# Bank-7 post-attention pipeline: one shared step counter replaced by per-stage semaphores, with batches interleaved in new slot tables

A Trainium2 kernel in raw Bass, reviewed for correctness before it was run.

## The reference

~~~python
import numpy as np
import jax
import jax.numpy as jnp
def _softmax(x, axis=-1):
    return jax.nn.softmax(x, axis=axis)
def _gelu(x):
    return jax.nn.gelu(x, approximate=True)
def _silu(x):
    return jax.nn.silu(x)
def _sigmoid(x):
    return jax.nn.sigmoid(x)
def _layernorm(x, axis=-1, eps=1e-05):
    m = jnp.mean(x, axis=axis, keepdims=True)
    v = jnp.var(x, axis=axis, keepdims=True)
    return (x - m) / jnp.sqrt(v + eps)
def _scatter_add(tgt, idx, src, axis=0):
    return tgt.at[idx].add(src)
def _segment_sum(src, seg, n):
    return jax.ops.segment_sum(src, seg, n)
kernel_name = 'mk_audio_tower_d1_tok_audfeat256_r4_fd8a9b'
def setup_inputs(seed: int=0):
    np.random.seed(seed)
    _w = jnp.asarray
    def _rec_inputs():
        import jax
        import jax.numpy as jnp
        _rk = jax.random.key(seed)
        x = 7.22013e-05 + 1.00017 * jax.random.normal(jax.random.fold_in(_rk, 1), (4, 750, 64), jnp.float32)
        return x
    x = _rec_inputs()
    def _L0_tok_setup():
        import jax, jax.numpy as jnp
        import numpy as np
        WIN = 9
        key = jax.random.key(seed)
        ks = jax.random.split(key, 4)
        N, L, C, U = (8, 1024, 64, 64)
        x = jax.random.normal(ks[0], (N, L, C), dtype=jnp.float32)
        W_qry = jax.random.normal(ks[1], (C, U), dtype=jnp.float32) * 0.05
        W_key = jax.random.normal(ks[2], (C, U), dtype=jnp.float32) * 0.05
        v = jax.random.normal(ks[3], (U,), dtype=jnp.float32) * 0.05
        b = jnp.zeros((U,), dtype=jnp.float32)
        return {'x': x, 'W_qry': W_qry, 'W_key': W_key, 'v': v, 'b': b}
    _L0_tok_all = _L0_tok_setup()
    _L0_tok_in = {k: v for k, v in _L0_tok_all.items() if k in ('W_qry', 'W_key', 'v', 'b')}
    del _L0_tok_all
    def _L0_attn_setup():
        import jax, jax.numpy as jnp
        import numpy as np
        SEQ_LEN = 512
        EMBED_DIM = 64
        BATCH = 8
        LN_EPS = 1e-05
        def _layernorm(x, g, b):
            mu = jnp.mean(x, axis=-1, keepdims=True)
            var = jnp.mean(jnp.square(x - mu), axis=-1, keepdims=True)
            return (x - mu) * jax.lax.rsqrt(var + LN_EPS) * g + b
        key = jax.random.key(seed)
        ks = jax.random.split(key, 8)
        C = EMBED_DIM
        x = jax.random.normal(ks[0], (BATCH, SEQ_LEN, C), dtype=jnp.float32)
        qkv_w = jax.random.normal(ks[1], (C, 3 * C), dtype=jnp.float32) * 0.02
        qkv_b = jnp.zeros((3 * C,), dtype=jnp.float32)
        proj_w = jax.random.normal(ks[2], (C, C), dtype=jnp.float32) * 0.02
        proj_b = jnp.zeros((C,), dtype=jnp.float32)
        ln1_g = jnp.ones((C,), dtype=jnp.float32)
        ln1_b = jnp.zeros((C,), dtype=jnp.float32)
        ln2_g = jnp.ones((C,), dtype=jnp.float32)
        ln2_b = jnp.zeros((C,), dtype=jnp.float32)
        bias_table = jax.random.truncated_normal(ks[3], -2.0, 2.0, (2 * SEQ_LEN - 1,), dtype=jnp.float32) * 0.02
        scale = jnp.asarray(1.0 / np.sqrt(C), dtype=jnp.float32)
        return {'x': x, 'ln1_g': ln1_g, 'ln1_b': ln1_b, 'qkv_w': qkv_w, 'qkv_b': qkv_b, 'bias_table': bias_table, 'scale': scale, 'proj_w': proj_w, 'proj_b': proj_b, 'ln2_g': ln2_g, 'ln2_b': ln2_b}
    _L0_attn_all = _L0_attn_setup()
    _L0_attn_in = {k: v for k, v in _L0_attn_all.items() if k in ('ln1_g', 'ln1_b', 'qkv_w', 'qkv_b', 'bias_table', 'scale', 'proj_w', 'proj_b', 'ln2_g', 'ln2_b')}
    del _L0_attn_all
    def _L0_ffn_setup():
        import jax, jax.numpy as jnp
        import numpy as np
        B, T, D, H, E = (16, 1024, 64, 128, 8)
        key = jax.random.key(seed)
        ks = jax.random.split(key, 5)
        x = jax.random.normal(ks[0], (B, T, D), dtype=jnp.float32)
        gate_w = jax.random.normal(ks[1], (D, E), dtype=jnp.float32) * 0.02
        gate_b = jnp.zeros((E,), dtype=jnp.float32)
        W1 = jax.random.normal(ks[2], (E, D, H), dtype=jnp.float32) * 0.02
        b1 = jnp.zeros((E, H), dtype=jnp.float32)
        W2 = jax.random.normal(ks[3], (E, H, D), dtype=jnp.float32) * 0.02
        b2 = jnp.zeros((E, D), dtype=jnp.float32)
        return {'x': x, 'gate_w': gate_w, 'gate_b': gate_b, 'W1': W1, 'b1': b1, 'W2': W2, 'b2': b2}
    _L0_ffn_all = _L0_ffn_setup()
    _L0_ffn_in = {k: v for k, v in _L0_ffn_all.items() if k in ('gate_w', 'gate_b', 'W1', 'b1', 'W2', 'b2')}
    del _L0_ffn_all
    return {'x': x, 'L0_tok_W_qry': _L0_tok_in['W_qry'], 'L0_tok_W_key': _L0_tok_in['W_key'], 'L0_tok_v': _L0_tok_in['v'], 'L0_tok_b': _L0_tok_in['b'], 'L0_attn_ln1_g': _L0_attn_in['ln1_g'], 'L0_attn_ln1_b': _L0_attn_in['ln1_b'], 'L0_attn_qkv_w': _L0_attn_in['qkv_w'], 'L0_attn_qkv_b': _L0_attn_in['qkv_b'], 'L0_attn_bias_table': _L0_attn_in['bias_table'], 'L0_attn_scale': _L0_attn_in['scale'], 'L0_attn_proj_w': _L0_attn_in['proj_w'], 'L0_attn_proj_b': _L0_attn_in['proj_b'], 'L0_attn_ln2_g': _L0_attn_in['ln2_g'], 'L0_attn_ln2_b': _L0_attn_in['ln2_b'], 'L0_ffn_gate_w': _L0_ffn_in['gate_w'], 'L0_ffn_gate_b': _L0_ffn_in['gate_b'], 'L0_ffn_W1': _L0_ffn_in['W1'], 'L0_ffn_b1': _L0_ffn_in['b1'], 'L0_ffn_W2': _L0_ffn_in['W2'], 'L0_ffn_b2': _L0_ffn_in['b2']}
def reference(x, L0_tok_W_qry, L0_tok_W_key, L0_tok_v, L0_tok_b, L0_attn_ln1_g, L0_attn_ln1_b, L0_attn_qkv_w, L0_attn_qkv_b, L0_attn_bias_table, L0_attn_scale, L0_attn_proj_w, L0_attn_proj_b, L0_attn_ln2_g, L0_attn_ln2_b, L0_ffn_gate_w, L0_ffn_gate_b, L0_ffn_W1, L0_ffn_b1, L0_ffn_W2, L0_ffn_b2):
    import jax
    import jax.numpy as jnp
    def _L0_tok_ref(x, W_qry, W_key, v, b):
        import jax, jax.numpy as jnp
        import numpy as np
        WIN = 9
        N, L, C = x.shape
        n_w = L - WIN + 1
        idx = jnp.arange(n_w)[:, None] + jnp.arange(WIN)[None, :]
        x_win = x[:, idx]
        x_ctr = x[:, WIN // 2:WIN // 2 + n_w]
        key = jnp.einsum('nwsc,cu->nwsu', x_win, W_key)
        qry = jnp.einsum('nwc,cu->nwu', x_ctr, W_qry)
        score = jnp.einsum('nwsu,u->nws', jnp.tanh(qry[:, :, None, :] + key + b), v)
        weight = jax.nn.softmax(score, axis=2)
        out = jnp.einsum('nwsc,nws->nwc', x_win, weight)
        return out
    def _L0_attn_ref(x, ln1_g, ln1_b, qkv_w, qkv_b, bias_table, scale, proj_w, proj_b, ln2_g, ln2_b):
        import jax, jax.numpy as jnp
        import numpy as np
        SEQ_LEN = 512
        EMBED_DIM = 64
        BATCH = 8
        LN_EPS = 1e-05
        def _layernorm(x, g, b):
            mu = jnp.mean(x, axis=-1, keepdims=True)
            var = jnp.mean(jnp.square(x - mu), axis=-1, keepdims=True)
            return (x - mu) * jax.lax.rsqrt(var + LN_EPS) * g + b
        B, N, C = x.shape
        h = _layernorm(x, ln1_g, ln1_b)
        qkv = h @ qkv_w + qkv_b
        q, k, v = jnp.split(qkv, 3, axis=-1)
        coords = jnp.arange(N)
        rel_idx = coords[None, :] - coords[:, None] + (N - 1)
        rel_bias = bias_table[rel_idx]
        attn = jnp.einsum('bnc,bmc->bnm', q, k) + rel_bias
        attn = jax.nn.softmax(attn, axis=-1) * scale
        out = jnp.einsum('bnm,bmc->bnc', attn, v)
        out = out @ proj_w + proj_b
        out = _layernorm(out, ln2_g, ln2_b)
        return out
    def _L0_ffn_ref(x, gate_w, gate_b, W1, b1, W2, b2):
        import jax, jax.numpy as jnp
        import numpy as np
        B, T, D, H, E = (16, 1024, 64, 128, 8)
        Bb, Tt, Dd = x.shape
        Ee = gate_w.shape[1]
        xf = x.reshape(-1, Dd)
        N = xf.shape[0]
        logits = xf @ gate_w + gate_b
        probs = jax.nn.softmax(logits, axis=-1)
        top2_vals, top2_idx = jax.lax.top_k(probs, 2)
        cw = jnp.zeros((N, Ee), dtype=xf.dtype).at[jnp.arange(N)[:, None], top2_idx].add(top2_vals)
        def step(acc, params):
            w1, bb1, w2, bb2, we = params
            h = jax.nn.gelu(xf @ w1 + bb1, approximate=False)
            y = h @ w2 + bb2
            return (acc + we[:, None] * y, None)
        out, _ = jax.lax.scan(step, jnp.zeros_like(xf), (W1, b1, W2, b2, cw.T))
        return out.reshape(Bb, Tt, Dd)
    h = _L0_tok_ref(x, L0_tok_W_qry, L0_tok_W_key, L0_tok_v, L0_tok_b)
    h = h + _L0_attn_ref(_layernorm(h, axis=-1), L0_attn_ln1_g, L0_attn_ln1_b, L0_attn_qkv_w, L0_attn_qkv_b, L0_attn_bias_table, L0_attn_scale, L0_attn_proj_w, L0_attn_proj_b, L0_attn_ln2_g, L0_attn_ln2_b)
    h = h + _L0_ffn_ref(_layernorm(h, axis=-1), L0_ffn_gate_w, L0_ffn_gate_b, L0_ffn_W1, L0_ffn_b1, L0_ffn_W2, L0_ffn_b2)
    return h
_drawn_inputs = setup_inputs
def setup_inputs(seed=0):
    import zlib
    import numpy as np
    out = dict(_drawn_inputs(seed))
    spreads = {'L0_tok_b': (0.0, 0.8),
     'L0_attn_ln1_g': (1.0, 0.6),
     'L0_attn_ln1_b': (0.0, 0.8),
     'L0_attn_qkv_b': (0.0, 0.41),
     'L0_attn_proj_b': (0.0, 0.1),
     'L0_attn_ln2_g': (1.0, 0.2),
     'L0_attn_ln2_b': (0.0, 0.1),
     'L0_ffn_gate_b': (0.0, 0.8),
     'L0_ffn_b1': (0.0, 0.8),
     'L0_ffn_b2': (0.0, 0.468)}
    factors = {'L0_tok_W_qry': 7.075,
     'L0_attn_qkv_w': 8.0,
     'L0_attn_bias_table': 8.0,
     'L0_attn_proj_w': 3.091,
     'L0_ffn_gate_w': 4.712,
     'L0_ffn_W1': 8.0,
     'L0_ffn_W2': 8.0}
    for name, (base, spread) in spreads.items():
        noise = np.random.default_rng([zlib.crc32(name.encode()), seed]).standard_normal(out[name].shape)
        drawn = base * np.exp(spread * noise) if base else spread * noise
        out[name] = jnp.asarray(drawn.astype(out[name].dtype))
    for name, factor in factors.items():
        out[name] = (out[name] * factor).astype(out[name].dtype)
    return out
~~~

## The kernel before

This version passed the check below.

Parts that the change does not touch are left out, as marked.

~~~python
from contextlib import ExitStack
import concourse.bass as bass
from concourse import mybir
ALU = mybir.AluOpType
ACT = mybir.ActivationFunctionType
AX = mybir.AxisListType
F32 = mybir.dt.float32
F32R = mybir.dt.float32r
B, L, C = 4, 750, 64
WIN = 9
NW = L - WIN + 1
P = 14 * WIN
NT = -(-NW // P)
NP = NT * P
HALF = NP // 2
TAIL = WIN - 1
GROUPS = NP // WIN + 1
TW = GROUPS * WIN
QKW = 776
H, E = 128, 8
EPS = 1e-5
BIG = 3.0e38
TABLE = 1023
EDGE = 96
NE = P - EDGE
LO = 32
RC = 3
MH = NW // 2
LEAD = 2 * NW - 2 - (TABLE - 1)
ZW = (NT - 1) * P + NW
GROUPS_T = P // WIN + 1
EXT = ZW + P
def at_least(eng, sem, value):
    if isinstance(value, int) and value <= 0:
        return
    eng.wait_ge(sem, value)
def by_slot(*batches):
    slots = {}
    for b, parts in enumerate(batches):
# ... lines 40 to 42 left out
def audio_tower(nc, xrow, xcol, w_qry, w_key, tok_v, tok_b, ln1_g, ln1_b, qkv_w, qkv_b, rtable, scale,
                proj_w, proj_b, ln2_g, ln2_b, gate_w, gate_b, w1, b1, w2, b2, out):
    with ExitStack() as ctx:
        def sb(name, shape, dt=F32):
            return ctx.enter_context(nc.sbuf_tensor(name, shape, dt))
        def sem(name):
            return ctx.enter_context(nc.semaphore(name))
        ps = ctx.enter_context(nc.psum_tensor("ps", [128, 8, 512], F32))
        table_ext = nc.dram_tensor("table_ext", (EXT,), F32)
# ... lines 52 to 120 left out
        pick_f = sc[0:LO + E, :, :].rearrange("p a m -> p (a m)")[:, 0:E * H].rearrange("p (e h) -> p e h", e=E)
        nS = hS
        flat = "p a r n -> p (a r n)"
        ts_f, th_f, tl_f = ts.ap().rearrange(flat), th.ap().rearrange(flat), tl.ap().rearrange(flat)
        cwS = tl_f[0:LO + E, 0:B * NP]
        qH = th_f[:, 0:B * NP].rearrange("p (b n) -> p b n", b=B)
        qL = [(tl_f if b < 2 else th_f)[:, (B + b % 2) * NP:(B + b % 2 + 1) * NP] for b in range(B)]
        RG, RH = 5, 6
        ge = ts_f[:, 0:RG * HALF].rearrange("p (k n) -> p k n", k=RG)
# ... lines 130 to 134 left out
        HI_DVE = (2, 5)
        x_in = [sem("x_in0"), sem("x_in1")]
        xrow_in, tokw_in, attw_in, ffnw_in = sem("xrow_in"), sem("tokw_in"), sem("attw_in"), sem("ffnw_in")
        ext_out, hankel_in, stored = sem("ext_out"), sem("hankel_in"), sem("stored")
        pad_set, blank_set, ident_set, const_set, edge_set, mask_step, b2_blank = (
            sem("pad_set"), sem("blank_set"), sem("ident_set"), sem("const_set"), sem("edge_set"),
            sem("mask_step"), sem("b2_blank"))
        prep_dve, prep_mm, prep_act, prep_pool = sem("prep_dve"), sem("prep_mm"), sem("prep_act"), sem("prep_pool")
        qk_mm, k_ev, q_ev = sem("qk_mm"), sem("k_ev"), sem("q_ev")
        sum_dve, sum_pool, tanh_h, tanh_f, tl_dve, tl_pool, f_mm = (
            sem("sum_dve"), sem("sum_pool"), sem("tanh_h"), sem("tanh_f"), sem("tl_dve"), sem("tl_pool"),
            sem("f_mm"))
        smax_chain, shifted, wexp, aw_done = sem("smax_chain"), sem("shifted"), sem("wexp"), sem("aw_done")
        f_copied, fT_mm, h0_off, s2_pow, s3_pow, s2_done, v9_blank = (
            sem("f_copied"), sem("fT_mm"), sem("h0_off"), sem("s2_pow"), sem("s3_pow"), sem("s2_done"),
            sem("v9_blank"))
        n1_even, n1_odd = sem("n1_even"), sem("n1_odd")
        awT_mm, awT_ev, tok_mm, ln1_chain, h0_out, ln1_var, ln1_pow, n1_done = (
            sem("awT_mm"), sem("awT_ev"), sem("tok_mm"), sem("ln1_chain"), sem("h0_out"), sem("ln1_var"),
            sem("ln1_pow"), sem("n1_done"))
        hT_mm, hS_h, hS_l, k_mm, kS_h, kS_l, v_mm, v_h, v_l = (
            sem("hT_mm"), sem("hS_h"), sem("hS_l"), sem("k_mm"), sem("kS_h"), sem("kS_l"), sem("v_mm"),
            sem("v_h"), sem("v_l"))
        q_mm, q_h, q_l, s_mm, s_max, p_done = (sem("q_mm"), sem("q_h"), sem("q_l"), sem("s_mm"),
                                               sem("s_max"), sem("p_done"))
        pT_mm, pT_hi, pT_lo, pv_mm = sem("pT_mm"), sem("pT_hi"), sem("pT_lo"), sem("pv_mm")
        rinv_done, o_read, o_bias, var2, h1_done, var3, n3_done = (
            sem("rinv_done"), sem("o_read"), sem("o_bias"), sem("var2"), sem("h1_done"), sem("var3"),
            sem("n3_done"))
        pool_chain, post_dve, post_mm, nS_h, nS_l, lg_shift, lg_exp, cw_done, cw_h, cw_l, base_done = (
            sem("pool_chain"), sem("post_dve"), sem("post_mm"), sem("nS_h"), sem("nS_l"), sem("lg_shift"),
            sem("lg_exp"), sem("cw_done"), sem("cw_h"), sem("cw_l"), sem("base_done"))
        up_mm, cb_mm, gelu_done, gw_done, gh_act, gh_dve, gl_pool, gl_dve, down_mm = (
            sem("up_mm"), sem("cb_mm"), sem("gelu_done"), sem("gw_done"), sem("gh_act"), sem("gh_dve"),
            sem("gl_pool"), sem("gl_dve"), sem("down_mm"))
        y_copied, yT_mm, y_add, y_sum = sem("y_copied"), sem("yT_mm"), sem("y_add"), sem("y_sum")
        TOKW, ATTW, FFNW = 8 * 16, 12 * 16, 13 * 16
        REST = L - (NT - 1) * P
        KCH = 2 * (WIN // RC)
        KC = 2 * B * E
        block = ctx.enter_context(nc.Block())
        S0 = B * NT
        def x(*slots):
            return tuple(S0 + n for n in slots)
        PE_POST = by_slot((14, 15, 16, 21, 22, 23), x(0, 1, 2, 9, 10, 11), x(14, 15, 17, 25, 26, 28),
                          x(30, 32, 34, 42, 43, 45))
        ACT_POST = by_slot((14, 15, 17, 21, 22), x(1, 2, 4, 10, 11), x(15, 16, 19, 26, 27),
                           x(31, 33, 36, 43, 44, 12, 13, 14, 25, 26, 27))
        DVE_POST = by_slot((7, 7, 7, 8, 8, 11, 11, 12, 12, 12, 15, 16, 17, 17, 17) + (18,) * 4 + (19,) * 4 + (20,) * 4
                           + (21,) * 4 + (22, 23, 23),
                           (13, 13, 13, 14, 14, 17, 17, 17, 18, 18) + x(1, 2, 3, 3, 3, 4, 4, 5, 5, 5, 6, 6, 6, 7, 7, 7,
                                                                       8, 8, 8, 9, 9, 10, 11, 12),
                           (20, 20, 20, 21, 21) + x(0, 0, 1, 1, 1, 15, 16, 18, 18, 18, 19, 20, 20, 20, 21, 21, 21,
                                                            22, 22, 22, 23, 23, 24, 24, 25, 25, 26, 27, 29),
                           x(5, 6, 7, 8, 9, 19, 20, 20, 21, 21, 31, 33, 35, 35, 35, 36, 37, 37, 37, 38, 38, 38,
                             39, 39, 39, 40, 40, 41, 41, 42, 42, 43, 44, 46))
        POOL_POST = by_slot((), (), (0, 0, 0, 0) + x(2, 2, 4, 6), x(1, 10, 10, 16, 23))
        def halves(bank, rows=128):
            return ps[0:rows, bank:bank + 2, 0:HALF]
        def cols(t):
            return t.rearrange("p (h n) -> p h n", h=2)
        def n_dve(k):
            return k // E * len(HI_DVE) + sum(e < k % E for e in HI_DVE)
        @block.sync
        def _(sp):
            def col(t):
                return t.rearrange("(c a) -> c a", a=1)
            sp.wait_ge(pad_set, 1)
            sp.dma_start(xT[:, 0, 0:L], xcol[0]).then_inc(x_in[0], 16)
            sp.wait_ge(blank_set, 1)
            for hf in range(2):
                rows = slice(C * hf, C * hf + C)
# ... lines 207 to 231 left out
            sp.dma_start(table_ext.ap()[LEAD + TABLE:EXT], rtable[0:rest]).then_inc(ext_out, 16)
            for dst, src, n in ((projb, proj_b, C), (g2b, ln2_g, C), (b2b, ln2_b, C), (gateb, gate_b, E)):
                sp.dma_start(dst[:, 0, :], bass.AP(src.tensor, 0, [[0, P], [1, n]])).then_inc(ffnw_in, 16)
            sp.wait_ge(ext_out, 48)
# ... lines 236 to 260 left out
        RP = RC - 1
        @block.gpsimd
        def _(pool):
# ... lines 264 to 268 left out
            nc.gpsimd.memset(pick_f, 0.0).then_inc(mask_step, 1)
            pool.wait_ge(mask_step, 3)
            nc.gpsimd.affine_select(out=ident[:, :], in_=ident[:, :], compare_op=ALU.not_equal, fill=1.0, base=0,
                                    pattern=[[-1, 128]], channel_multiplier=1).then_inc(ident_set, 1)
# ... lines 273 to 275 left out
            nc.gpsimd.affine_select(out=pick_f, in_=pick_f, compare_op=ALU.not_equal, fill=1.0, base=0,
                                    pattern=[[-1, E], [0, H]], channel_multiplier=1).then_inc(mask_step, 1)
            pool.wait_ge(mask_step, 4)
            nc.gpsimd.affine_select(out=bandf, in_=bandf, compare_op=ALU.is_ge, fill=0.0, base=TAIL,
                                    pattern=[[-1, GROUPS_T * WIN]], channel_multiplier=1)
# ... lines 281 to 284 left out
            nc.gpsimd.memset(half_neg[:, :], -0.5).then_inc(const_set, 1)
            pool.wait_ge(mask_step, 5)
            nc.gpsimd.tensor_copy(picker[:, :, :], pick_f).then_inc(prep_pool, 1)
            for k in range(KCH + 1):
                if k < KCH:
                    j = k // (WIN // RC)
                    pool.wait_ge(k_ev, j + 1)
                    pool.wait_ge(q_ev, j + 1)
                    if k >= 2:
                        pool.wait_ge(tl_dve, RP * (k - 1))
                        pool.wait_ge(tl_pool, k - 1)
                    add_window(nc.gpsimd, k, RP).then_inc(sum_pool, 1)
                if k >= 1:
                    pool.wait_ge(tanh_f, k)
                    pool.wait_ge(tanh_h, k)
                    at_least(pool, f_mm, k - 2)
                    low_part(nc.gpsimd, k - 1, RP).then_inc(tl_pool, 1)
            def split(hi, lo, src, after=None):
                nc.gpsimd.tensor_copy(hi, src).then_inc(prep_pool, 1)
                n[0] += 1
                pool.wait_ge(prep_pool, n[0])
                nc.gpsimd.tensor_tensor(lo, src, f32(hi), ALU.subtract)
            n = [1]
            pool.wait_ge(const_set, 1)
            for j in range(2):
                pool.wait_ge(ln1_var, j + 1)
                nc.gpsimd.tensor_tensor(ln[:, 5, :], ln[:, 4, :], half_neg[:, :], ALU.pow).then_inc(ln1_pow, 1)
                pool.wait_ge(ln1_pow, 2 * j + 1)
                nc.gpsimd.tensor_tensor(ln[:, 6, :], ln[:, 0, :], ln[:, 5, :], ALU.mult).then_inc(ln1_pow, 1)
                if j == 0:
                    pool.wait_ge(ffnw_in, FFNW)
                    split(gate_h[:, :], gate_l[:, :], gatew[:, :])
                    split(b2_h[:, :], b2_l[:, :], b2s[:, :])
# ... lines 318 to 320 left out
            nc.gpsimd.memset(f32(cwS[:, :]), 0.0).then_inc(prep_pool, 1)
            pool.wait_ge(n1_even, 2)
            pool.wait_ge(n1_odd, 2)
            for b in range(B):
                nc.gpsimd.tensor_tensor(h0[:, b, :, :], h0[:, b, :, :], b2b[:, :, :].to_broadcast([P, NT, C]),
                                        ALU.add).then_inc(h0_off, 1)
            pool.wait_ge(h0_off, B)
            links = [0]
            def link(ins):
                links[0] += 1
                ins.then_inc(pool_chain, 1)
                pool.wait_ge(pool_chain, links[0])
            def post(b, part):
                def wide(t):
                    return t[:, :, :].to_broadcast([P, NT, C])
                def rows(t):
                    return t.unsqueeze(2).to_broadcast([P, NT, C])
                o = ob[:, b % 2, :, :]
                once, again = n3[b][:, :, 0, :], n3[b][:, :, 1, :]
                if part == 0:
                    pool.wait_ge(o_read, 2 * b + 2)
                    link(nc.gpsimd.tensor_tensor(o, o, ol[:, b % 2, :, :], ALU.add))
                    nc.gpsimd.tensor_tensor(o, o, wide(projb), ALU.add).then_inc(o_bias, 1)
                if part == 1:
                    pool.wait_ge(var2, b + 1)
                    link(nc.gpsimd.tensor_tensor(ln2[:, 5, :], ln2[:, 4, :], half_neg[:, 0:NT], ALU.pow))
                    nc.gpsimd.tensor_tensor(ln2[:, 6, :], ln2[:, 0, :], ln2[:, 5, :], ALU.mult).then_inc(s2_pow, 1)
                if part == 2 and b < B - 1:
                    pool.wait_ge(s2_pow, b + 1)
                    link(nc.gpsimd.tensor_tensor(o, o, rows(ln2[:, 5, :]), ALU.mult))
                    link(nc.gpsimd.tensor_tensor(o, o, rows(ln2[:, 6, :]), ALU.add))
                if part == 3:
                    if b == B - 1:
                        pool.wait_ge(s2_done, 1)
                    link(nc.gpsimd.tensor_tensor(o, o, wide(g2b), ALU.mult))
                    nc.gpsimd.tensor_tensor(h1[:, b, :, :], o, h0[:, b, :, :], ALU.add).then_inc(h1_done, 1)
                if part == 4:
                    pool.wait_ge(var3, b + 1)
                    link(nc.gpsimd.tensor_tensor(ln3[:, 5, :], ln3[:, 4, :], half_neg[:, 0:NT], ALU.pow))
                    nc.gpsimd.tensor_tensor(ln3[:, 6, :], ln3[:, 0, :], ln3[:, 5, :], ALU.mult).then_inc(s3_pow, 1)
                if part == 5:
                    pool.wait_ge(s3_pow, b + 1)
                    at_least(pool, post_mm, 6 * (b - 2) + 2)
                    link(nc.gpsimd.tensor_tensor(once, h1[:, b, :, :], rows(ln3[:, 5, :]), ALU.mult))
                if part == 6:
                    link(nc.gpsimd.tensor_tensor(once, once, rows(ln3[:, 6, :]), ALU.add))
                if part == 7:
                    nc.gpsimd.tensor_copy(again, once).then_inc(n3_done, 1)
            for b, parts in ((0, (0, 1, 2, 3)), (1, (0,)), (0, (4, 5, 6, 7)), (1, (1, 2, 3)), (2, (0,)),
                             (1, (4, 5, 6, 7)), (2, (1, 2, 3))):
                for part in parts:
                    post(b, part)
            for k in range(KC):
                for b, part in POOL_POST.get(S0 + k, ()):
                    post(b, part)
                if k < KC and k % E not in HI_DVE:
                    pool.wait_ge(gh_act, k + 1 - n_dve(k + 1))
                    at_least(pool, down_mm, k - RH + 1)
                    nc.gpsimd.tensor_tensor(gl[:, k % RH, :], gw[:, k % RG, :], f32(gh[:, k % RH, :]),
                                            ALU.subtract).then_inc(gl_pool, 1)
        @block.vector
        def _(dve):
# ... lines 383 to 396 left out
            v_high, v_low = (bass.AP(v9, 2 * n, [[4 * WIN * WIN, 128], [4 * WIN + 4, WIN], [1, 2]]) for n in range(2))
            nc.vector.tensor_copy(v_high, v2[:, :].unsqueeze(1).to_broadcast(nine)).then_inc(prep_dve, 1)
            dve.wait_ge(prep_dve, 1)
            nc.vector.tensor_tensor(v_low, v2[:, :].unsqueeze(1).to_broadcast(nine), f32(v_high),
                                    ALU.subtract).then_inc(prep_dve, 1)
            def queries(j):
                dve.wait_ge(qk_mm, j + 1)
                nc.vector.tensor_scalar(cols(qbuf[:, j, 4:4 + NP]), halves(6), tokb[:, 0:1], None,
                                        ALU.add).then_inc(q_ev, 1)
            def weights():
                dve.wait_ge(attw_in, ATTW)
# ... lines 408 to 415 left out
            def weights_out():
                dve.wait_ge(prep_mm, 3)
                dve.wait_ge(prep_act, 1)
                nc.vector.tensor_tensor(qkc[:, :], ps[:, 6, 0:2], qkb[:, :], ALU.add).then_inc(prep_dve, 1)
                nc.vector.tensor_tensor(tvc[:, :], ps[0:C, 6, 2:3], bvc[:, :], ALU.add).then_inc(prep_dve, 1)
            def values_folded():
                dve.wait_ge(prep_mm, 4)
# ... lines 423 to 429 left out
                nc.vector.scalar_tensor_tensor(out=projb[:, 0, :], in0=ps[0:P, 6, 256:256 + C],
                                               scalar=scalec[0:P, 0:1], in1=projb[:, 0, :], op0=ALU.mult,
                                               op1=ALU.add).then_inc(prep_dve, 1)
            def window_softmax(j):
                f = ps[0:P, 4 + j, 0:NT * WIN * 4].rearrange("p (i r l h) -> p i r l h", r=WIN, l=2, h=2)
# ... lines 435 to 445 left out
            def window_weights(j):
# ... lines 447 to 451 left out
                for h in range(2):
# ... lines 453 to 456 left out
                    ins.then_inc(aw_done, 1)
                nc.vector.tensor_reduce(mx[:, j, :], es[:, j, :, :], AX.X, ALU.add).then_inc(smax_chain, 1)
                dve.wait_ge(smax_chain, 4 * j + 3)
                nc.vector.reciprocal(rs[:, j, :], mx[:, j, :]).then_inc(smax_chain, 1)
# ... lines 461 to 532 left out
            def first_splits(b):
                dve.wait_ge(kS_h, b + 1)
                nc.vector.scalar_tensor_tensor(out=cols(kS[C:128, b, :]), in0=ps[C:128, 2:4, 0:HALF],
                                               scalar=qkc[C:128, 1:2], in1=cols(f32(kS[C:128, b, :])),
                                               op0=ALU.add, op1=ALU.subtract).then_inc(kS_l, 1)
                dve.wait_ge(q_h, b + 1)
                nc.vector.scalar_tensor_tensor(out=cols(qL[b]), in0=halves(0), scalar=qkc[:, 0:1],
# ... lines 540 to 567 left out
            def scores(n):
# ... lines 569 to 573 left out
                nc.vector.tensor_tensor_reduce(
                    out=sc[:, i % 2, :].rearrange("p (h m) -> p h m", h=2), in0=s, in1=bias, scale=-1.0, scalar=BIG,
                    op0=ALU.add, op1=ALU.min, accum_out=nmax[:, i % 2:i % 2 + 1]).then_inc(s_max, 1)
            def probs_low(n):
                i = n
# ... lines 579 to 584 left out
            def attention_out(n):
# ... lines 586 to 592 left out
                o = ps[0:P, 6, 0:3 * 2 * C].rearrange("p (i l c) -> p i l c", l=2, c=C)
                r = rinv[:, tiles].unsqueeze(2).to_broadcast([P, 3, C])
                nc.vector.tensor_tensor(ob[:, b % 2, tiles, :], o[:, :, 0, :], r, ALU.mult)
                nc.vector.tensor_tensor(ol[:, b % 2, tiles, :], o[:, :, 1, :], r, ALU.mult).then_inc(o_read, 1)
            links = [0]
            def post(b, part):
                def link(ins):
                    links[0] += 1
                    return ins.then_inc(post_dve, 1)
                def wide(t):
                    return t.unsqueeze(2).to_broadcast([P, NT, E])
                lg, eq, p, s1, s2 = (pt[:, n, :, :] for n in range(5))
                top, total, inv, first = (pm[:, n, :] for n in range(4))
                rk = rank[:, :].unsqueeze(1).to_broadcast([P, NT, E])
                def pick(step, src, sel):
                    if step == 0:
                        link(nc.vector.tensor_reduce(top, src, AX.X, ALU.max))
                    if step == 1:
                        link(nc.vector.tensor_tensor(eq, src, wide(top), ALU.is_equal))
                    if step == 2:
                        link(nc.vector.tensor_tensor(eq, eq, rk, ALU.mult))
                    if step == 3:
                        link(nc.vector.tensor_reduce(first, eq, AX.X, ALU.max))
                    if step == 4:
                        link(nc.vector.tensor_tensor(sel, eq, wide(first), ALU.is_equal))
                at_least(dve, post_dve, links[0])
                if part < 5:
                    if part == 0:
                        dve.wait_ge(o_bias, b + 1)
                    ins = row_moments(part, link, ob[:, b % 2, :, :], st2, ln2, 1.0 / C, EPS)
                    if part == 4:
                        ins.then_inc(var2, 1)
                elif part < 10:
                    if part == 5:
                        dve.wait_ge(h1_done, b + 1)
                    ins = row_moments(part - 5, link, h1[:, b, :, :], st3, ln3, 1.0 / C, EPS)
                    if part == 9:
                        ins.then_inc(var3, 1)
                elif part < 12:
                    h = part - 10
                    dve.wait_ge(nS_h, 2 * b + h + 1)
                    c = slice(HALF * h, HALF * h + HALF)
                    nc.vector.tensor_tensor(nS[C:128, b, c], ps[C:128, 7, 0:HALF], f32(nS[C:128, b, c]),
                                            ALU.subtract).then_inc(nS_l, 1)
                elif part == 12:
                    dve.wait_ge(post_mm, 6 * b + 3)
                    link(nc.vector.tensor_tensor(lg, ps[0:P, 7, 0:NT * E].rearrange("p (i e) -> p i e", e=E),
                                                 gateb[:, :, :].to_broadcast([P, NT, E]), ALU.add))
                elif part == 13:
                    link(nc.vector.tensor_reduce(top, lg, AX.X, ALU.max))
                elif part == 14:
                    nc.vector.tensor_tensor(lg, lg, wide(top), ALU.subtract).then_inc(lg_shift, 1)
                elif part == 15:
                    dve.wait_ge(lg_exp, b + 1)
                    link(nc.vector.tensor_reduce(total, lg, AX.X, ALU.add))
                elif part == 16:
                    link(nc.vector.reciprocal(inv, total))
                elif part == 17:
                    link(nc.vector.tensor_tensor(p, lg, wide(inv), ALU.mult))
                elif part < 23:
                    pick(part - 18, p, s1)
                elif part == 23:
                    link(nc.vector.scalar_tensor_tensor(out=lg, in0=s1, scalar=-2.0, in1=p, op0=ALU.mult, op1=ALU.add))
                elif part < 29:
                    pick(part - 24, lg, s2)
                elif part == 29:
                    link(nc.vector.tensor_tensor(s1, s1, s2, ALU.add))
                elif part == 30:
                    nc.vector.tensor_tensor(cws[:, :, :], s1, p, ALU.mult).then_inc(cw_done, 1)
                elif part < 33:
                    h = part - 31
                    dve.wait_ge(cw_h, 2 * b + h + 1)
                    c = slice(NP * b + HALF * h, NP * b + HALF * h + HALF)
                    nc.vector.tensor_tensor(cwS[LO:LO + E, c], ps[0:E, 7, 0:HALF], f32(cwS[0:E, c]),
                                            ALU.subtract).then_inc(cw_l, 1)
                else:
                    dve.wait_ge(post_mm, 6 * b + 6)
                    nc.vector.tensor_tensor(h1[:, b, :, :], ps[0:P, 7, 0:NT * C].rearrange("p (i c) -> p i c", c=C),
                                            h1[:, b, :, :], ALU.add).then_inc(base_done, 1)
            scores(0)
            scores(1)
            for n in range(B * NT):
                if n >= 3 and n % 3 == 0:
                    attention_out(n // 3 - 1)
                probs_low(n)
                if n + 2 < B * NT:
                    scores(n + 2)
                for b, part in DVE_POST.get(n, ()):
                    post(b, part)
            attention_out(2 * B - 1)
            def y_down(n):
                b, hf = n // 2, n % 2
                tiles = slice(3 * hf, 3 * hf + 3)
                dve.wait_ge(yT_mm, n + 1)
                y = ps[0:P, 6, 0:3 * 128].rearrange("p (t l c) -> p t l c", l=2, c=C)
                nc.vector.tensor_tensor(yo[:, b, tiles, :], y[:, :, 0, :], h1[:, b, tiles, :], ALU.add).then_inc(y_add, 1)
                dve.wait_ge(y_add, n + 1)
                nc.vector.tensor_tensor(yo[:, b, tiles, :], y[:, :, 1, :], yo[:, b, tiles, :], ALU.add).then_inc(y_sum, 1)
            for k in range(KC + 1):
                for b, part in DVE_POST.get(S0 + k, ()):
                    post(b, part)
                if k < KC:
                    dve.wait_ge(gelu_done, k + 1)
                    dve.wait_ge(cb_mm, k + 1)
                    at_least(dve, gl_pool, k - RG + 1 - n_dve(k - RG + 1) if k >= RG else 0)
                    nc.vector.tensor_tensor(gw[:, k % RG, :], ge[:, k % RG, :], ps[:, 2 + k % 2, 0:HALF],
                                            ALU.mult).then_inc(gw_done, 1)
# ... lines 700 to 716 left out
        def _(act):
# ... lines 718 to 803 left out
                at_least(act, pv_mm, n - 1)
                for h in range(2):
                    act.wait_ge(pT_mm, 2 * n + h + 1)
                    nc.scalar.activation(pT_h[:, i % 2, HALF * h:HALF * h + HALF], ps[0:P, 4 + h, 0:HALF],
                                         ACT.Copy).then_inc(pT_hi, 1)
            def post(b, part):
                if 5 <= part < 8:
                    act.wait_ge(s2_pow, b + 1)
                    for i in range(2 * (part - 5), 2 * (part - 5) + 2):
                        o = ob[:, b % 2, i, :]
                        ins = nc.scalar.activation(o, o, ACT.Identity, bias=ln2[:, 6, i:i + 1], scale=ln2[:, 5, i:i + 1])
                    if part == 7:
                        ins.then_inc(s2_done, 1)
                if part >= 8:
                    act.wait_ge(s3_pow, b + 1)
                    at_least(act, post_mm, 6 * (b - 2) + 2)
                    for i in range(2 * (part - 8), 2 * (part - 8) + 2):
                        ins = nc.scalar.activation(n3[b][:, i, :, :], h1[:, b, i, :].unsqueeze(1).to_broadcast([P, 2, C]),
                                                   ACT.Identity, bias=ln3[:, 6, i:i + 1], scale=ln3[:, 5, i:i + 1])
                    if part == 10:
                        ins.then_inc(n3_done, 1)
                if part < 2:
                    h = part
                    act.wait_ge(post_mm, 6 * b + h + 1)
                    nc.scalar.activation(nS[:, b, HALF * h:HALF * h + HALF], ps[:, 7, 0:HALF],
                                         ACT.Copy).then_inc(nS_h, 1)
                if part == 2:
                    act.wait_ge(lg_shift, b + 1)
                    nc.scalar.activation(pt[:, 0, :, :], pt[:, 0, :, :], ACT.Exp).then_inc(lg_exp, 1)
                if part in (3, 4):
                    h = part - 3
                    act.wait_ge(post_mm, 6 * b + h + 4)
                    if b == 0 and h == 0:
                        act.wait_ge(prep_pool, 7)
                    nc.scalar.activation(cwS[0:E, NP * b + HALF * h:NP * b + HALF * h + HALF], ps[0:E, 7, 0:HALF],
                                         ACT.Copy).then_inc(cw_h, 1)
            probs(0)
            for n in range(B * NT):
                probs_high(n)
                if n + 1 < B * NT:
                    probs(n + 1)
                for b, part in ACT_POST.get(n, ()):
                    post(b, part)
            HI_LAG = 2
            for k in range(KC + HI_LAG):
                for b, part in ACT_POST.get(S0 + k, ()):
                    post(b, part)
                if k < KC:
# ... lines 852 to 864 left out
        def _(pe):
            mm, tp = nc.tensor.matmul, nc.tensor.transpose
            def split_mm(o, pairs, start=True, stop=True):
                for n, (a, b) in enumerate(pairs):
                    ins = mm(o, a, b, start=start and n == 0, stop=stop and n == len(pairs) - 1)
# ... lines 870 to 954 left out
            def rows_up(b):
                pe.wait_ge(n1_odd if b % 2 else n1_even, b // 2 + 1)
                at_least(pe, v_l, b - 1)
                if b == 0:
# ... lines 959 to 1011 left out
            def scores(n):
                b, i = n // NT, n % NT
                at_least(pe, s_max, n - 1)
                for h in range(2):
                    keys = kS[:, b, (MH - 1) * h:(MH - 1) * h + MH + 1]
                    ins = split_mm(ps[0:P, 2 * (i % 2) + h, 0:MH + 1],
                                   [(qH[:, b, P * i:P * i + P], keys), (qL[b][:, P * i:P * i + P], keys)])
                ins.then_inc(s_mm, 1)
            def probs_up(n):
# ... lines 1021 to 1025 left out
                for m in range(NT):
                    ins = tp(ps[0:P, 4 + m // 3, P * (m % 3):P * (m % 3) + P], pr[:, i % 2, P * m:P * m + P],
                             ident[0:P, 0:P])
                    if m % 3 == 2:
                        ins.then_inc(pT_mm, 1)
            def values(n):
                b, i = n // NT, n % NT
                if i % 3 == 0:
                    at_least(pe, o_read, n // 3)
                o = ps[0:P, 6, 2 * C * (i % 3):2 * C * (i % 3) + 2 * C]
                for part, (pT, ready) in enumerate(((pT_h, pT_hi), (pT_l, pT_lo))):
                    for m in range(NT):
                        if m % 3 == 0:
                            pe.wait_ge(ready, 2 * n + m // 3 + 1)
                        ins = mm(o, pT[:, i % 2, P * m:P * m + P], v_hl[:, b, m, :, :].rearrange("p l c -> p (l c)"),
                                 start=(part == 0 and m == 0), stop=(part == 1 and m == NT - 1))
                ins.then_inc(pv_mm, 1)
            def post(b, step):
                if step < 2:
                    if step == 0:
                        pe.wait_ge(n3_done, b + 1)
                        at_least(pe, base_done, b)
                    else:
                        pe.wait_ge(nS_l, 2 * b + 1)
                    for i in range(3):
                        ins = tp(ps[:, 7, P * i:P * i + P],
                                 n3[b][:, 3 * step + i, :, :].rearrange("p d c -> p (d c)"), ident[0:P, 0:P])
                elif step == 2:
                    pe.wait_ge(nS_l, 2 * b + 2)
                    if b == 0:
                        pe.wait_ge(prep_pool, 7)
                    for i in range(NT):
                        x = nS[:, b, P * i:P * i + P]
                        ins = split_mm(ps[0:P, 7, E * i:E * i + E], [(x, gate_h[:, :]), (x, gate_l[:, :])])
                elif step < 5:
                    if step == 3:
                        pe.wait_ge(cw_done, b + 1)
                    else:
                        pe.wait_ge(cw_l, 2 * b + 1)
                    for i in range(3):
                        ins = tp(ps[0:E, 7, P * i:P * i + P], cws[:, 3 * (step - 3) + i, :], ident[0:P, 0:P])
                else:
                    pe.wait_ge(cw_l, 2 * b + 2)
                    for i in range(NT):
                        c = cwS[:, NP * b + P * i:NP * b + P * i + P]
                        ins = split_mm(ps[0:P, 7, C * i:C * i + C], [(c, b2_h[:, :]), (c, b2_l[:, :])])
                ins.then_inc(post_mm, 1)
            scores(0)
            scores(1)
            for n in range(B * NT):
                probs_up(n)
                if n + 2 < B * NT:
                    scores(n + 2)
                values(n)
                for b, step in PE_POST.get(n, ()):
                    post(b, step)
            def up(k):
                n, e = k // E, k % E
                b, hf = n // 2, n % 2
                x = nS[:, b, HALF * hf:HALF * hf + HALF]
                at_least(pe, gelu_done, k - 1)
                split_mm(ps[:, k % 2, 0:HALF], [(w1_h[:, e, :], x), (w1_l[:, e, :], x)]).then_inc(up_mm, 1)
                at_least(pe, gw_done, k - 1)
                mm(ps[:, 2 + k % 2, 0:HALF], picker[:, e, :], cwS[:, HALF * n:HALF * n + HALF],
                   start=True, stop=True).then_inc(cb_mm, 1)
            def down(k):
                n, e = k // E, k % E
                if e in HI_DVE:
                    pe.wait_ge(gl_dve, n_dve(k + 1))
                else:
                    pe.wait_ge(gl_pool, k + 1 - n_dve(k + 1))
                if e == 0:
                    at_least(pe, y_copied, n - 1)
                w = w2_hl[:, e, :, :].rearrange("p l c -> p (l c)")
                split_mm(ps[:, 4 + n % 2, 0:HALF], [(w, gh[:, k % RH, :]), (w, gl[:, k % RH, :])],
                         start=(e == 0), stop=(e == E - 1)).then_inc(down_mm, 1)
            def y_rows(n):
# ... lines 1103 to 1108 left out
            LAG = 5
            for k in range(KC + LAG):
                if k % (2 * E) == 0 and k < KC:
                    pe.wait_ge(base_done, k // (2 * E) + 1)
                if k == E:
                    pe.wait_ge(o_read, 2 * B)
# ... lines 1115 to 1123 left out
_INS = ['x', 'x_columns', 'L0_tok_W_qry', 'L0_tok_W_key', 'L0_tok_v', 'L0_tok_b', 'L0_attn_ln1_g', 'L0_attn_ln1_b',
# ... lines 1125 to 1127 left out
def kernel(**inputs):
# ... lines 1129 to 1133 left out
    for name in _INS:
# ... lines 1135 to 1145 left out
        args.append(nc.dram_tensor(f"in_{name}", a.shape, mybir.dt.from_np(a.dtype), kind="ExternalInput").ap())
    args.append(nc.dram_tensor("out_0", (B, NW, C), F32, kind="ExternalOutput").ap())
# ... lines 1148 to 1151 left out
~~~

## The change

The post-attention chain (second norm transposes, router logits, combine-weight transposes, base term) shares PSUM bank 7. It was forced to run batch by batch because consumers counted the single semaphore `post_mm` and PE's step 0 waited for the previous batch's `base_done`. The change gives each stage its own semaphore and makes each PE step wait for whatever last drained bank 7. The early steps of one batch can then run between the stages of another. The slot tables for PE, ACT, DVE and Pool are retuned to use that freedom.

~~~diff
--- before.py
+++ after.py
@@ -147,8 +147,9 @@
         smax_chain, shifted, wexp, aw_done = sem("smax_chain"), sem("shifted"), sem("wexp"), sem("aw_done")
         f_copied, fT_mm, h0_off, s2_pow, s3_pow, s2_done, v9_blank = (
             sem("f_copied"), sem("fT_mm"), sem("h0_off"), sem("s2_pow"), sem("s3_pow"), sem("s2_done"),
             sem("v9_blank"))
+        n3T_mm, lg_mm, lg_read, cwT_mm, b2_mm = sem("n3T_mm"), sem("lg_mm"), sem("lg_read"), sem("cwT_mm"), sem("b2_mm")
         n1_even, n1_odd = sem("n1_even"), sem("n1_odd")
         awT_mm, awT_ev, tok_mm, ln1_chain, h0_out, ln1_var, ln1_pow, n1_done = (
             sem("awT_mm"), sem("awT_ev"), sem("tok_mm"), sem("ln1_chain"), sem("h0_out"), sem("ln1_var"),
             sem("ln1_pow"), sem("n1_done"))
@@ -175,21 +176,22 @@
         block = ctx.enter_context(nc.Block())
         S0 = B * NT
         def x(*slots):
             return tuple(S0 + n for n in slots)
-        PE_POST = by_slot((14, 15, 16, 21, 22, 23), x(0, 1, 2, 9, 10, 11), x(14, 15, 17, 25, 26, 28),
-                          x(30, 32, 34, 42, 43, 45))
-        ACT_POST = by_slot((14, 15, 17, 21, 22), x(1, 2, 4, 10, 11), x(15, 16, 19, 26, 27),
-                           x(31, 33, 36, 43, 44, 12, 13, 14, 25, 26, 27))
+        PE_POST = by_slot((14, 15, 16, 21, 22, 23), (20,) + x(0, 2, 11, 13, 15), x(6, 9, 16, 25, 27, 29),
+                          x(30, 32, 34, 43, 45, 47))
+        ACT_POST = by_slot((14, 15, 17, 21, 22), (20,) + x(1, 5, 12, 14), x(7, 10, 19, 26, 28),
+                           x(31, 33, 37, 44, 46, 14, 15, 16, 22, 23, 24))
         DVE_POST = by_slot((7, 7, 7, 8, 8, 11, 11, 12, 12, 12, 15, 16, 17, 17, 17) + (18,) * 4 + (19,) * 4 + (20,) * 4
                            + (21,) * 4 + (22, 23, 23),
-                           (13, 13, 13, 14, 14, 17, 17, 17, 18, 18) + x(1, 2, 3, 3, 3, 4, 4, 5, 5, 5, 6, 6, 6, 7, 7, 7,
-                                                                       8, 8, 8, 9, 9, 10, 11, 12),
-                           (20, 20, 20, 21, 21) + x(0, 0, 1, 1, 1, 15, 16, 18, 18, 18, 19, 20, 20, 20, 21, 21, 21,
-                                                            22, 22, 22, 23, 23, 24, 24, 25, 25, 26, 27, 29),
-                           x(5, 6, 7, 8, 9, 19, 20, 20, 21, 21, 31, 33, 35, 35, 35, 36, 37, 37, 37, 38, 38, 38,
-                             39, 39, 39, 40, 40, 41, 41, 42, 42, 43, 44, 46))
-        POOL_POST = by_slot((), (), (0, 0, 0, 0) + x(2, 2, 4, 6), x(1, 10, 10, 16, 23))
+                           (13, 13, 13, 14, 14, 17, 17, 17, 18, 18, 21) + x(1, 3, 3, 4, 5, 5, 6, 6, 6, 7, 7, 7, 8, 8, 8,
+                                                                           9, 9, 9, 10, 10, 12, 14, 16),
+                           (20, 20, 20, 21, 21) + x(0, 0, 0, 0, 1, 7, 10, 17, 17, 18) + x(19, 19) + x(20) * 4 + x(21) * 4 + x(22) * 4
+                           + x(23, 23, 26, 28, 30),
+                           x(9, 10, 10, 10, 11, 17, 18, 18, 18, 19, 31, 33, 35, 35, 36, 37, 37) + x(38) * 4 + x(39) * 4
+                           + x(40) * 4 + x(41, 41, 44, 46, 48))
+        POOL_POST = by_slot((), (), (0, 0, 0, 0) + x(1, 2, 3, 4), x(6, 10, 10, 15, 19))
+        assert all(sum(p[0] == b for ps in DVE_POST.values() for p in ps) == 34 for b in range(B))
         def halves(bank, rows=128):
             return ps[0:rows, bank:bank + 2, 0:HALF]
         def cols(t):
             return t.rearrange("p (h n) -> p h n", h=2)
@@ -359,9 +361,9 @@
                     link(nc.gpsimd.tensor_tensor(ln3[:, 5, :], ln3[:, 4, :], half_neg[:, 0:NT], ALU.pow))
                     nc.gpsimd.tensor_tensor(ln3[:, 6, :], ln3[:, 0, :], ln3[:, 5, :], ALU.mult).then_inc(s3_pow, 1)
                 if part == 5:
                     pool.wait_ge(s3_pow, b + 1)
-                    at_least(pool, post_mm, 6 * (b - 2) + 2)
+                    at_least(pool, n3T_mm, 2 * (b - 1))
                     link(nc.gpsimd.tensor_tensor(once, h1[:, b, :, :], rows(ln3[:, 5, :]), ALU.mult))
                 if part == 6:
                     link(nc.gpsimd.tensor_tensor(once, once, rows(ln3[:, 6, :]), ALU.add))
                 if part == 7:
@@ -634,12 +636,13 @@
                     c = slice(HALF * h, HALF * h + HALF)
                     nc.vector.tensor_tensor(nS[C:128, b, c], ps[C:128, 7, 0:HALF], f32(nS[C:128, b, c]),
                                             ALU.subtract).then_inc(nS_l, 1)
                 elif part == 12:
-                    dve.wait_ge(post_mm, 6 * b + 3)
-                    link(nc.vector.tensor_tensor(lg, ps[0:P, 7, 0:NT * E].rearrange("p (i e) -> p i e", e=E),
-                                                 gateb[:, :, :].to_broadcast([P, NT, E]), ALU.add))
+                    dve.wait_ge(lg_mm, b + 1)
+                    nc.vector.tensor_tensor(lg, ps[0:P, 7, 0:NT * E].rearrange("p (i e) -> p i e", e=E),
+                                            gateb[:, :, :].to_broadcast([P, NT, E]), ALU.add).then_inc(lg_read, 1)
                 elif part == 13:
+                    dve.wait_ge(lg_read, b + 1)
                     link(nc.vector.tensor_reduce(top, lg, AX.X, ALU.max))
                 elif part == 14:
                     nc.vector.tensor_tensor(lg, lg, wide(top), ALU.subtract).then_inc(lg_shift, 1)
                 elif part == 15:
@@ -665,9 +668,9 @@
                     c = slice(NP * b + HALF * h, NP * b + HALF * h + HALF)
                     nc.vector.tensor_tensor(cwS[LO:LO + E, c], ps[0:E, 7, 0:HALF], f32(cwS[0:E, c]),
                                             ALU.subtract).then_inc(cw_l, 1)
                 else:
-                    dve.wait_ge(post_mm, 6 * b + 6)
+                    dve.wait_ge(b2_mm, b + 1)
                     nc.vector.tensor_tensor(h1[:, b, :, :], ps[0:P, 7, 0:NT * C].rearrange("p (i c) -> p i c", c=C),
                                             h1[:, b, :, :], ALU.add).then_inc(base_done, 1)
             scores(0)
             scores(1)
@@ -815,25 +818,25 @@
                     if part == 7:
                         ins.then_inc(s2_done, 1)
                 if part >= 8:
                     act.wait_ge(s3_pow, b + 1)
-                    at_least(act, post_mm, 6 * (b - 2) + 2)
+                    at_least(act, n3T_mm, 2 * (b - 1))
                     for i in range(2 * (part - 8), 2 * (part - 8) + 2):
                         ins = nc.scalar.activation(n3[b][:, i, :, :], h1[:, b, i, :].unsqueeze(1).to_broadcast([P, 2, C]),
                                                    ACT.Identity, bias=ln3[:, 6, i:i + 1], scale=ln3[:, 5, i:i + 1])
                     if part == 10:
                         ins.then_inc(n3_done, 1)
                 if part < 2:
                     h = part
-                    act.wait_ge(post_mm, 6 * b + h + 1)
+                    act.wait_ge(n3T_mm, 2 * b + h + 1)
                     nc.scalar.activation(nS[:, b, HALF * h:HALF * h + HALF], ps[:, 7, 0:HALF],
                                          ACT.Copy).then_inc(nS_h, 1)
                 if part == 2:
                     act.wait_ge(lg_shift, b + 1)
                     nc.scalar.activation(pt[:, 0, :, :], pt[:, 0, :, :], ACT.Exp).then_inc(lg_exp, 1)
                 if part in (3, 4):
                     h = part - 3
-                    act.wait_ge(post_mm, 6 * b + h + 4)
+                    act.wait_ge(cwT_mm, 2 * b + h + 1)
                     if b == 0 and h == 0:
                         act.wait_ge(prep_pool, 7)
                     nc.scalar.activation(cwS[0:E, NP * b + HALF * h:NP * b + HALF * h + HALF], ps[0:E, 7, 0:HALF],
                                          ACT.Copy).then_inc(cw_h, 1)
@@ -1039,38 +1042,40 @@
                             pe.wait_ge(ready, 2 * n + m // 3 + 1)
                         ins = mm(o, pT[:, i % 2, P * m:P * m + P], v_hl[:, b, m, :, :].rearrange("p l c -> p (l c)"),
                                  start=(part == 0 and m == 0), stop=(part == 1 and m == NT - 1))
                 ins.then_inc(pv_mm, 1)
+            last_post = []
             def post(b, step):
+                if last_post:
+                    c, s = last_post[-1]
+                    pe.wait_ge(*((nS_l, 2 * c + s + 1), (nS_l, 2 * c + s + 1), (lg_read, c + 1), (cw_l, 2 * c + s - 2),
+                                 (cw_l, 2 * c + s - 2), (base_done, c + 1))[s])
+                last_post.append((b, step))
                 if step < 2:
-                    if step == 0:
-                        pe.wait_ge(n3_done, b + 1)
-                        at_least(pe, base_done, b)
-                    else:
-                        pe.wait_ge(nS_l, 2 * b + 1)
+                    pe.wait_ge(n3_done, b + 1)
                     for i in range(3):
                         ins = tp(ps[:, 7, P * i:P * i + P],
                                  n3[b][:, 3 * step + i, :, :].rearrange("p d c -> p (d c)"), ident[0:P, 0:P])
+                    ins.then_inc(n3T_mm, 1)
                 elif step == 2:
                     pe.wait_ge(nS_l, 2 * b + 2)
                     if b == 0:
                         pe.wait_ge(prep_pool, 7)
                     for i in range(NT):
-                        x = nS[:, b, P * i:P * i + P]
-                        ins = split_mm(ps[0:P, 7, E * i:E * i + E], [(x, gate_h[:, :]), (x, gate_l[:, :])])
+                        y = nS[:, b, P * i:P * i + P]
+                        ins = split_mm(ps[0:P, 7, E * i:E * i + E], [(y, gate_h[:, :]), (y, gate_l[:, :])])
+                    ins.then_inc(lg_mm, 1)
                 elif step < 5:
-                    if step == 3:
-                        pe.wait_ge(cw_done, b + 1)
-                    else:
-                        pe.wait_ge(cw_l, 2 * b + 1)
+                    pe.wait_ge(cw_done, b + 1)
                     for i in range(3):
                         ins = tp(ps[0:E, 7, P * i:P * i + P], cws[:, 3 * (step - 3) + i, :], ident[0:P, 0:P])
+                    ins.then_inc(cwT_mm, 1)
                 else:
                     pe.wait_ge(cw_l, 2 * b + 2)
                     for i in range(NT):
                         c = cwS[:, NP * b + P * i:NP * b + P * i + P]
                         ins = split_mm(ps[0:P, 7, C * i:C * i + C], [(c, b2_h[:, :]), (c, b2_l[:, :])])
-                ins.then_inc(post_mm, 1)
+                    ins.then_inc(b2_mm, 1)
             scores(0)
             scores(1)
             for n in range(B * NT):
                 probs_up(n)
~~~

## The check

The check is the build for the chip, then a run in the instruction-level simulator with its race detector on. The run must end, and the outputs must be finite and agree with the reference within bounds. The ways it can end:

A. it passes
B. a data race: two accesses to the same memory (SBUF, PSUM or DRAM) that nothing orders, a PSUM bank conflict among them
C. a semaphore race: a wait that different increments can meet, or an increment or clear that is not ordered with a wait and can change what the wait sees
D. deadlock or hang: instructions wait on each other for ever, whether the build finds the cycle, the simulator stops, or the run times out
E. NaN or inf turns up in an output or on the way
F. wrong values: finite, but they differ from the reference by more than the check allows
G. a read of memory that was never written or still holds another tile's data, or an access out of bounds
H. the build refuses the kernel: no space, an operand or instruction that the hardware rules do not allow, or a check of the builder such as low-precision accumulation
I. the chip stops the program with an error

## The review, before the run

**Bank 7, the main risk.** With NT = 6 and S0 = 24, the PE order from `PE_POST` is:
- b0s0, s1, s2 at 14–16, then b1s0 at 20
- b0s3, s4, s5 at 21–23, then b1s1 at x0 and b1s2 at x2
- b2s0 at x6, b2s1 at x9, then b1s3, s4, s5 at x11, x13, x15
- b2s2 at x16, b2s3–5 at x25, x27, x29, then all of b3

Each step first waits on the last reader of the previous occupant through `last_post`.
- Steps 0 and 1 wait `nS_l` 2c+1 and 2c+2. DVE waits `nS_h` before its own read, so ACT's read is covered too.
- Step 2 waits `lg_read` c+1.
- Steps 3 and 4 wait `cw_l` 2c+1 and 2c+2, which likewise follow ACT's `cw_h`.
- Step 5 waits `base_done` c+1.

So no writer overlaps a reader in the bank. The explicit waits dropped from steps 0, 1 and 4 are covered by this chain.

**Counter order.** Each new semaphore is raised by one engine in batch order. `n3T_mm` runs b0, b0, b1, b1, b2, b2, b3, b3, so `2 * b + h + 1` names the right transpose. `cwT_mm` follows the same pattern. `lg_mm`, `lg_read` and `b2_mm` rise once per batch.

`n3_done` comes from Pool (b0–b2) and ACT (b3). ACT's increment at x24 follows its `n3T_mm` 6 wait, which PE raises only after `n3_done` 3. The two cannot be confused.

**Buffers used again.**
- `n3[b]`: the guard `n3T_mm, 2 * (b - 1)` is 2 for b2 and 4 for b3. That is exactly both transposes of batch b−2, as the old 6(b−2)+2 was.
- `pt` and `pm` are single. Part 12 of each batch (x3, x17, x35) follows part 30 of the one before (21, x10, x23).
- `cws` is single. Part 30 of b+1 follows `lg_mm` of b+1, and PE raises that after steps 3 and 4 of b in all three cases.
- `lg` after part 12: the `post_dve` link is gone, but part 13 waits `lg_read, b + 1`, so the same-engine read is still ordered.
- `ln2` and `ln3`: b3 part 0 waits `o_bias` 4 and part 5 waits `h1_done` 4. Both come from Pool after its last use for b2.
- `nS` shares storage with `hS`. b1 is now written from slot 20, after PE has passed b1's attention.

**Tables.** Each DVE batch has 34 entries: 15+16+3, 11+23, 5+10+2+12+5 and 17+12+5. Pool's slots 0 for b2 are never looked up, and those parts run in the loop before. The ACT indices for b3 put parts 5–7 at x14–16 and 8–10 at x22–24.

**Deadlock.** DVE slot k needs `up(k-1)`. Pool slot k generally needs ACT slot k+1. The tight places are:
- PE at 21 needs `nS_l` 3 and `cw_done` 1, both from DVE slot 21. These need only PE's slot-20 post and the `scores(23)` issued earlier in PE's slot 21.
- PE at x6 needs `n3_done` 3 from Pool x4, which needs ACT x5 and `up(5)`.
- Pool x10 needs `var2` 4 from DVE x11. DVE x10 asks only for `gl_pool` 4, which is Pool slot 5 or earlier.
- Pool x15 needs `s2_done` from ACT x16. ACT needs only `s2_pow` 4 from Pool x10.
- ACT x22 needs `s3_pow` 4 from Pool x19, which needs at most ACT x20.
- PE's `base_done` wait at k = 16 and k = 48 is met by DVE part 33 at the top of the same slot. Step 5 was issued at x15 and x47.

The last item deserves the least trust. Its slack fell from four and two slots to none. It would hang if the unshown tail of DVE slot 15 or 47 waited on PE slot 16 or 48. The y path (`down` ends at PE 8n+12, then copy, transpose, add) gives no reason for that.

**Other checks.** `post_mm` has no visible users left; a hidden one would hang. About 106 named semaphores fit in the 256 on the core, of which some are reserved. The arithmetic, shapes and dtypes are unchanged. Renaming `x` to `y` in the PE `post` is harmless.

A 87%, B 3%, C 2%, D 4%, E 0.5%, F 1.5%, G 1%, H 0.7%, I 0.3%.

Forecast: A.

## The result

The version passed the check.

## An earlier try

An earlier version of this change deadlocked:

~~~text
DeadlockException: Deadlock detected!
simulate(): machine quiescent with 13 timeline(s) still parked — deadlock:
  core 0 I-105: parked on SemWait { wait: SyncWait { sync_type: semaphore, id: 205, ant_name: Some("y_sum"), wait_mode: sem_ge_imm, wait_value: Some(2), wait_reg: None }, receive_overhead_ns: 0 }
  core 0 I-1248: parked on SemWait { wait: SyncWait { sync_type: semaphore, id: 195, ant_name: Some("gelu_done"), wait_mode: sem_ge_imm, wait_value: Some(14), wait_reg: None }, receive_overhead_ns: 11 }
  core 0 I-2062: parked on SemWait { wait: SyncWait { sync_type: semaphore, id: 137, ant_name: Some("s2_pow"), wait_mode: sem_ge_imm, wait_value: Some(4), wait_reg: None }, receive_overhead_ns: 8 }
  core 0 I-2063: parked on DeviceAcquire { device: Engine { engine: Activation, component: WAIT_STAGE }, role: OTHER, parts: DeviceParts { mask: 65535, mode: 0 } }
  core 0 I-2065: parked on DeviceAcquire { device: Engine { engine: Activation, component: WAIT_STAGE }, role: OTHER, parts: DeviceParts { mask: 65535, mode: 0 } }
[cut]
~~~

From that version to this one:

~~~diff
--- before.py
+++ after.py
@@ -171,31 +171,32 @@
         y_copied, yT_mm, y_add, y_sum = sem("y_copied"), sem("yT_mm"), sem("y_add"), sem("y_sum")
         TOKW, ATTW, FFNW = 8 * 16, 12 * 16, 13 * 16
         REST = L - (NT - 1) * P
         KCH = 2 * (WIN // RC)
         KC = 2 * B * E
         block = ctx.enter_context(nc.Block())
         S0 = B * NT
         def x(*slots):
             return tuple(S0 + n for n in slots)
-        PE_POST = by_slot((14, 15, 16, 21, 22, 23), (20,) + x(0, 2, 11, 13, 15), x(6, 9, 16, 26, 28, 30),
-                          x(23, 25, 32, 42, 44, 46))
-        ACT_POST = by_slot((14, 15, 17, 21, 22), (20,) + x(1, 5, 12, 14), x(7, 10, 19, 27, 29),
-                           x(24, 26, 35, 43, 45, 13, 14, 15, 20, 21, 22))
+        PE_POST = by_slot((14, 15, 16, 21, 22, 23), (20,) + x(0, 2, 11, 13, 15), x(6, 9, 16, 25, 27, 29),
+                          x(30, 32, 34, 43, 45, 47))
+        ACT_POST = by_slot((14, 15, 17, 21, 22), (20,) + x(1, 5, 12, 14), x(7, 10, 19, 26, 28),
+                           x(31, 33, 37, 44, 46, 14, 15, 16, 22, 23, 24))
         DVE_POST = by_slot((7, 7, 7, 8, 8, 11, 11, 12, 12, 12, 15, 16, 17, 17, 17) + (18,) * 4 + (19,) * 4 + (20,) * 4
                            + (21,) * 4 + (22, 23, 23),
                            (13, 13, 13, 14, 14, 17, 17, 17, 18, 18, 21) + x(1, 3, 3, 4, 5, 5, 6, 6, 6, 7, 7, 7, 8, 8, 8,
                                                                            9, 9, 9, 10, 10, 12, 14, 16),
-                           (20, 20, 20, 21, 21) + x(0, 0, 0, 0, 1, 7, 10, 17, 17, 18, 19, 19, 20, 20, 20, 21, 21, 21,
-                                                    22, 22, 22, 23, 23, 23, 24, 24, 27, 29, 31),
-                           x(10, 11, 11, 12, 12, 17, 18, 18, 19, 19, 24, 26, 33, 33, 34, 35, 35, 36, 36, 36, 37, 37, 37,
-                             38, 38, 38, 39, 39, 39, 40, 40, 43, 45, 47))
-        POOL_POST = by_slot((), (), (0, 0, 0, 0) + x(1, 2, 3, 4), x(6, 13, 13, 16, 20))
+                           (20, 20, 20, 21, 21) + x(0, 0, 0, 0, 1, 7, 10, 17, 17, 18) + x(19, 19) + x(20) * 4 + x(21) * 4 + x(22) * 4
+                           + x(23, 23, 26, 28, 30),
+                           x(9, 10, 10, 10, 11, 17, 18, 18, 18, 19, 31, 33, 35, 35, 36, 37, 37) + x(38) * 4 + x(39) * 4
+                           + x(40) * 4 + x(41, 41, 44, 46, 48))
+        POOL_POST = by_slot((), (), (0, 0, 0, 0) + x(1, 2, 3, 4), x(6, 10, 10, 15, 19))
+        assert all(sum(p[0] == b for ps in DVE_POST.values() for p in ps) == 34 for b in range(B))
         def halves(bank, rows=128):
             return ps[0:rows, bank:bank + 2, 0:HALF]
         def cols(t):
             return t.rearrange("p (h n) -> p h n", h=2)
         def n_dve(k):
             return k // E * len(HI_DVE) + sum(e < k % E for e in HI_DVE)
         @block.sync
         def _(sp):
             def col(t):
~~~

## Which parts matter

Each of these was run through the same check:

- the change without its part at lines 1043 to 1053 (from `def post(b, step):`) of the kernel before: deadlocked ("DeadlockException: Deadlock detected! / simulate(): machine quiescent with 50 timeline(s) still parked — deadlock: /   core 0 I-105: parked on SemWait { wait: SyncWait { sync_type: semaphore, id: 205, ant_name: Some("y_sum"), wait_mode: sem_ge_imm, wait_value: Some(2), wait_reg: None }, receive_overhead_ns: 0 }")
- the change without its part at lines 1058 to 1072 (from `x = nS[:, b, P * i:P * i + P]`) of the kernel before: was refused by the build ("AssertionError: I-3214: 2 semaphore updates (n3T_mm, post_mm) on one instruction; bass accepts 1. The compiler would reject post_mm. Put post_mm on a later instruction. /   line 1154, in kernel: audio_tower(nc, *args) /   line 867, in audio_tower: @block.tensor")

## Why

**Bank 7 stays ordered although batches now interleave.** PE's `post` starts with a wait chosen from `last_post[-1]`, so each step after the first waits for the last reader of whatever it is about to overwrite:
- Steps 0 and 1 are drained by `(nS_l, 2 * c + s + 1)`. DVE raises `nS_l` after waiting `nS_h`, so ACT's earlier read is covered.
- Step 2 is drained by `(lg_read, c + 1)`.
- Steps 3 and 4 are drained by `(cw_l, 2 * c + s - 2)`.
- Step 5 is drained by `(base_done, c + 1)`.

A wait tied to the step's own batch would not do. Slot 20 puts step 0 of batch 1 after step 2 of batch 0, so the reader that matters belongs to another batch. A version with only the `last_post` wait removed was not run.

**The old counts could not stay.** The new order is b0 steps 0–2, b1 step 0, b0 steps 3–5. Under the old count, ACT's part 3 of batch 0 waited `post_mm` 4, which b1's step 0 would now satisfy before b0's combine weights were transposed. With `cwT_mm`, `2 * b + h + 1`, only the right stage counts. This slip was not run.

**The slot tables decide whether it ends.** The earlier try differs only in the tables and one build-time assert, and it deadlocked.
- There, ACT's part 5 of batch 3 sat at x13, ahead of that slot's gelu, waiting `s2_pow` 4.
- Pool raises `s2_pow` 4 in part 1 of batch 3, which sat at Pool x13, after the `gl` of trip k = 12.
- That `gl` waits `gh_act` at 13 − 3 = 10. The tenth trip not in `HI_DVE` is k = 12.
- With `HI_LAG = 2`, ACT issues that high part at slot 14, behind its own wait at x13. The cycle closes.

The log agrees: one instruction is parked on `s2_pow` 4 and another on `gelu_done` 14, and the fourteenth gelu is ACT trip 13. The ACT body after `if k < KC:` is left out, so the lag is read from its name and the loop bound.

The rule is that a Pool post at slot p can need ACT slot p + 1, so an ACT post that waits on it belongs at p + 2 or later. Now `s2_pow` is at Pool x10 against ACT x14, and `s3_pow` is at Pool x19 against ACT x22. The earlier table also had x20 against x20 for `s3_pow`. That would close a second cycle through `gl` of k = 19, though the run stopped before it could show.

The added assert would not have caught this: the earlier DVE table also has 34 entries per batch.

**The same-engine read of `lg`.** Part 12 now raises `lg_read` instead of `post_dve`, and part 13 gained `dve.wait_ge(lg_read, b + 1)`. Without that wait, part 13 would read `lg` unordered, and the Trainium skill's page "VectorE: DVE Perf Modes" says program order alone does not make that safe. Not run.

**What the partial runs show.** Restoring the old start of PE's `post` deadlocked. The refused build still had `n3T_mm` on the instruction, so that increment belongs to the first part. Restoring the old lines therefore leaves ACT's `n3T_mm` waits with no increment. It also brings back `at_least(pe, base_done, b)`, which at slot 20 asks for `base_done` 1 before PE has issued batch 0's step 5. Either is enough, and the run does not separate them or test `last_post` alone. The refused build shows only that two updates met on one instruction.

**Not settled:** how much spare room the other posts have, which table edits beyond the `s2_pow` and `s3_pow` spacing were needed, and whether the schedule is faster.

## On a chip

No run on a chip is shown. The Trainium skill's page "PSUM — Partial Sum Buffer" says the hardware does not arbitrate two engines on one bank and quadrant but raises an error and can corrupt data; by the code, the visible post-attention bank-7 accesses are ordered by semaphores attached to the engine instructions themselves. Nothing shown settles the speed of the new tables.

## The review in hindsight

The forecast was right. Two steps decided it: working out the PE order slot by slot and matching every `last_post` wait to the last reader of bank 7, and applying "Pool slot k generally needs ACT slot k+1" to the cross-engine posts.

That rule, with Pool part 1 at x10 and ACT part 5 at x14, is what keeps this version out of the earlier try's `s2_pow` cycle. The review used it for `s3_pow` ("which needs at most ACT x20"). For `s2_pow` it wrote only "ACT needs only `s2_pow` 4 from Pool x10" and left out the last link: Pool x10 sits behind `gl` of k = 9, whose high part comes at ACT x11, three slots before x14.

The review gave the least trust to PE's `base_done` wait at k = 16 and 48. That was fair for these tables, where the wait has no spare slot, and the pass shows that it held. The earlier try shows that the spacing between ACT's and Pool's batch 3 posts can close a cycle too, and the `HI_LAG = 2` line and the two tables were enough to see that.

## What to carry to other kernels

When posts are moved by hand between the in-order streams of several engines, convert each cross-engine wait into slots: find the last instruction ahead of the producer, the slot at which the other engine feeds it, and any lag such as `HI_LAG`. A waiter on that other engine must come after that feed in its program order; in the earlier try the waiter sat at ACT slot 13 and the feed at ACT slot 14, and the kernel deadlocked. A count of table entries shows that every part has an entry, not that its slot is ever reached or that the order can run. When interleaving breaks the fixed order behind one shared counter, give each stage its own counter, check that each stage still runs in batch order, and make each write to a shared bank wait on every reader of its actual predecessor, or on the last one where that reader has itself waited for the others.
